# A change to a kernel

A Trainium2 kernel in raw Bass. Each change is traced through the code before it is run; then its result is given, and at the end why.

## The inputs

From the reference program:

~~~python
kernel_name = 'mk_sandwich_d1_jaxref_r4_adb6c4'
~~~

The reference program's inputs, by name, type and shape:

~~~text
L0_attn_hidden_states: float32 [4, 1024, 256]
L0_attn_attention_mask: float32 [4, 256]
L0_attn_rel_embeddings: float32 [128, 256]
L0_attn_Wq: float32 [256, 256]
L0_attn_bq: float32 [256]
L0_attn_Wk: float32 [256, 256]
L0_attn_bk: float32 [256]
L0_attn_Wv: float32 [256, 256]
L0_attn_bv: float32 [256]
L0_attn_Wo: float32 [256, 256]
L0_attn_bo: float32 [256]
L0_attn_ln_scale: float32 [256]
L0_attn_ln_bias: float32 [256]
L0_ffn_W1: float32 [8, 256, 1024]
L0_ffn_b1: float32 [8, 1024]
L0_ffn_W2: float32 [8, 1024, 256]
L0_ffn_b2: float32 [8, 256]
L0_ffn_Wr: float32 [256, 8]
L0_ffn_br: float32 [8]
~~~

## The kernel

This version passes the check below. Parts that the changes do not touch are left out, as marked.

~~~python
from contextlib import ExitStack
import numpy as np
import concourse.bass as bass
from concourse import mybir
from concourse.alu_op_type import AluOpType as ALU
F32 = mybir.dt.float32
BF16 = mybir.dt.bfloat16
I32 = mybir.dt.int32
U32 = mybir.dt.uint32
ACT = mybir.ActivationFunctionType
AX = mybir.AxisListType
P = 128
B, S, D = 4, 1024, 256
TOK = B * S
NT = TOK // P
H, DH = 16, 16
N = B * H
QT = S // P
# ... lines 19 to 21 left out
SCALE = float(1.0 / np.sqrt(np.float32(DH * 3)))
# ... lines 23 to 26 left out
PARTS = 3
QPARTS = (0, 1, 0, 0, 1, 2)
KPARTS = (0, 1, 1, 2, 0, 0)
KROWS = len(QPARTS) * DH
XROWS = KROWS + 9
EPS, EPS_ATT = 1e-5, 1e-7
ROUND = float(1.5 * 2 ** 23)
def buckets():
    rel = np.arange(-(S - 1), S)
# ... lines 36 to 38 left out
    far = np.ceil(ratio * np.float32(mid - 1)) + mid
    return rel, np.where(a <= mid, a, far * np.sign(rel)).astype(np.int64)
def constants():
# ... lines 42 to 46 left out
    for r in range(P, S):
        assert (c2p(r), p2c(r), c2p(-r), p2c(-r)) == (right, right, left, left)
    pick = np.zeros((2, NBUCKET, 2 * P), np.float32)
    for v in range(BAND):
        for tab, r, table in ((0, P - 1 - v, c2p), (1, v - (P - 1), p2c)):
            pick[tab, table(r), v] += 1
            pick[tab, right if r >= 0 else left, v] -= 1
# ... lines 54 to 62 left out
    fold = np.zeros((P, DH), np.float32)
    fold[np.arange(P), np.arange(P) % 32 % DH] = np.arange(P) % 32 < DH
    side = np.zeros((P, 2, 8), np.float32)
    side[np.arange(P), :, np.arange(P) // DH] = 1.0
# ... lines 67 to 69 left out
def build(nc, x, Wq, bq, Wk, bk, Wv, bv, Wo, bo, rel_emb, ln_s, ln_b, W1, b1, W2, b2, Wr, br,
          c_pick, c_masks, c_fold, c_side, c_steps, out):
    ctx = ExitStack()
    with ctx:
        def sem(name):
            return ctx.enter_context(nc.semaphore(name))
# ... lines 76 to 78 left out
        split_d = dram("split_d", [2, PARTS, N * DH, S], BF16)
        far_d = dram("far_d", [2, 2, N, PARTS, S], BF16)
        v_d = dram("v_d", [N, S, DH])
        pick_d = dram("pick_d", [2, PARTS, N * DH, 2 * P], BF16)
        skew_d = dram("skew_d", [2, 2, QT, P * W3 + 2 * P])
        posT_d = dram("posT_d", [P, 2 * 2 * 8])
        ctx_d = dram("ctx_d", [N, S, DH])
# ... lines 86 to 89 left out
        spread(nc, sem, Wk, bk, rel_emb, c_pick, c_masks, c_side, pick_d, skew_d, xs_d, posT_d)
        project(nc, sem, x, Wq, bq, Wk, bk, Wv, bv, c_masks, posT_d, xn_d, split_d, far_d, v_d)
        attend(nc, sem, c_masks, c_fold, split_d, far_d, v_d, pick_d, skew_d, ctx_d)
# ... lines 93 to 101 left out
def view(t, offset, dims):
    return bass.AP(tensor=t, offset=offset, ap=dims)
class Stages:
# ... lines 105 to 108 left out
    def before(self, step):
        return step * len(self.names) + 1
def spread(nc, sem, Wk, bk, rel_emb, c_pick, c_masks, c_side, pick_d, skew_d, xs_d, posT_d):
    with ExitStack() as ctx:
        def sb(name, shape, dt=F32):
            return ctx.enter_context(nc.sbuf_tensor("s_" + name, shape, dt))
        def ps(name, shape):
            return ctx.enter_context(nc.psum_tensor("s_" + name, shape, F32))
# ... lines 117 to 128 left out
        part = sb("part", [P, PARTS, 2, 2, 2 * P], BF16)
# ... lines 130 to 136 left out
        def _(sp):
# ... lines 138 to 145 left out
            for i in range(2):
                for j in range(2):
                    for t in range(QT):
# ... lines 149 to 154 left out
            for b in range(B):
                for tab in range(2):
                    for n in range(PARTS):
                        sp.dma_start(pick_d[tab, n, b * D:(b + 1) * D, :].rearrange("(c p) v -> p c v", p=P),
                                     part[:, n, tab, :, :]).then_inc(stored, 16)
            sp.dma_start(posT_d[:, :], far_w[:, :, :, :].rearrange("p c s h -> p (c s h)")).then_inc(stored, 16)
            sp.wait_ge(stored, 16 * (4 * QT + ET + B * 2 * PARTS + 1))
        @block.tensor
        def _(pe):
# ... lines 164 to 173 left out
            for c in range(2):
                nc.tensor.transpose(posT_ps[:, c, :], pos[:, c * P:(c + 1) * P], ident)
                for tab in range(2):
                    last = nc.tensor.matmul(pick_ps[:, tab, c, :], pos[:, c * P:(c + 1) * P], pick[:, tab, :],
# ... lines 178 to 180 left out
        def _(act):
# ... lines 182 to 187 left out
            for tab in range(2):
                last = nc.scalar.copy(pick32[:, tab, :, :], pick_ps[:, tab, :, :])
            last.then_inc(act_made, 1)
            act.wait_ge(act_made, 4)
            nc.scalar.copy(part[:, 0, :, :, :], pick32[:, :, :, :]).then_inc(act_made, 1)
            act.wait_ge(dve_made, 3)
            nc.scalar.copy(part[:, 1, :, :, :], rest[:, :, :, :]).then_inc(act_made, 1)
        @block.vector
        def _(dve):
# ... lines 197 to 204 left out
            nc.vector.tensor_tensor(rest[:, :, :, :], pick32[:, :, :, :], part[:, 0, :, :, :], ALU.subtract).then_inc(dve_made, 1)
            dve.wait_ge(act_made, 6)
            nc.vector.tensor_tensor(part[:, 2, :, :, :], rest[:, :, :, :], part[:, 1, :, :, :], ALU.subtract).then_inc(dve_made, 1)
def project(nc, sem, x, Wq, bq, Wk, bk, Wv, bv, c_masks, posT_d, xn_d, split_d, far_d, v_d):
    G = 512
    GT = G // P
    with ExitStack() as ctx:
        def sb(name, shape, dt=F32):
            return ctx.enter_context(nc.sbuf_tensor("p_" + name, shape, dt))
        def ps(name, shape):
            return ctx.enter_context(nc.psum_tensor("p_" + name, shape, F32))
# ... lines 216 to 226 left out
        part = sb("part", [P, PARTS, 4, G], BF16)
        far32, far_rest = sb("far32", [16, 4, G]), sb("far_rest", [16, 4, G])
        far_part = sb("far_part", [16, PARTS, 4, G], BF16)
# ... lines 230 to 234 left out
        pe_s = Stages(sem("p_pe"), "turned", "qk", "v", "far")
        act_s = Stages(sem("p_act"), "root", "xT", "hi", "mid", "far32", "far_hi", "far_mid")
        dve_s = Stages(sem("p_dve"), "stats", "moments", "eps", "inverse", "normal", "qk", "v", "rest", "lo",
                       "far_rest", "far_lo")
        STORES = 1 + 2 * 2 * PARTS + 2 * 2 * 2 * PARTS + H
# ... lines 240 to 244 left out
        def _(sp):
            loads = [(wq[:, :, :], Wq.rearrange("(k p) n -> p k n", p=P)),
# ... lines 247 to 250 left out
                     (bv_b[:, :], view(bv.tensor, 0, [[0, P], [1, D]])),
# ... lines 252 to 256 left out
            with sp.Fori(0, B) as b:
                for g in range(2):
                    step = b * 2 + g
                    row = b * S + g * G
                    hold(sp, dve_s.sem, dve_s.before(step))
                    sp.dma_start(xt[:, :, :], view(x.tensor, row * D, [[D, P], [P * D, GT], [1, D]])).then_inc(xin, 16)
                    hold(sp, dve_s.sem, dve_s.after(step, "normal"))
                    sp.dma_start(view(xn_d, row * D, [[D, P], [P * D, GT], [1, D]]), xn[:, :, :]).then_inc(stored, 16)
                    hold(sp, dve_s.sem, dve_s.after(step, "v"))
                    for h in range(H):
                        sp.dma_start(view(v_d, (b * (H * S) + (h * S + g * G)) * DH, [[DH, P], [P * DH, GT], [1, DH]]),
                                     v32[:, :, h * DH:(h + 1) * DH]).then_inc(stored, 16)
                    hold(sp, dve_s.sem, dve_s.after(step, "lo"))
                    for m in range(4):
                        for n in range(PARTS):
                            at = ((m // 2 * PARTS + n) * (N * DH) + m % 2 * P) * S + g * G
                            sp.dma_start(view(split_d, b * (D * S) + at, [[S, P], [1, G]]), part[:, n, m, :]).then_inc(stored, 16)
                    hold(sp, dve_s.sem, dve_s.after(step, "far_lo"))
                    for m in range(4):
                        for s in range(2):
                            for n in range(PARTS):
                                at = (((m // 2 * 2 + s) * N + m % 2 * 8) * PARTS + n) * S + g * G
                                sp.dma_start(view(far_d, b * (H * PARTS * S) + at, [[PARTS * S, 8], [1, G]]),
# ... lines 280 to 282 left out
        def _(dve):
            dve.sem_inc(dve_s.sem, 1)
            dve.wait_ge(loaded, 16 * 8)
            with dve.Fori(0, TOK // G) as step:
# ... lines 287 to 299 left out
                nc.vector.reciprocal(rstd[:, :], std[:, :]).then_inc(s.sem, 1)
                dve.wait_ge(s.sem, s.after(step, "inverse"))
# ... lines 302 to 314 left out
                nc.vector.tensor_tensor(rest[:, :, :], qk32[:, :, :], part[:, 0, :, :], ALU.subtract).then_inc(s.sem, 1)
                dve.wait_ge(act_s.sem, act_s.after(step, "mid"))
                nc.vector.tensor_tensor(part[:, 2, :, :], rest[:, :, :], part[:, 1, :, :], ALU.subtract).then_inc(s.sem, 1)
# ... lines 318 to 323 left out
        def _(act):
            act.sem_inc(act_s.sem, 1)
            with act.Fori(0, TOK // G) as step:
# ... lines 327 to 329 left out
                act.wait_ge(pe_s.sem, pe_s.after(step, "turned"))
                nc.scalar.copy(xT[:, :, :], tr[:, :, :]).then_inc(s.sem, 1)
                act.wait_ge(dve_s.sem, dve_s.after(step, "qk"))
                nc.scalar.copy(part[:, 0, :, :], qk32[:, :, :]).then_inc(s.sem, 1)
                act.wait_ge(dve_s.sem, dve_s.after(step, "rest"))
                nc.scalar.copy(part[:, 1, :, :], rest[:, :, :]).then_inc(s.sem, 1)
                act.wait_ge(pe_s.sem, pe_s.after(step, "far"))
                nc.scalar.copy(far32[:, :, :], big[0:16, :, :]).then_inc(s.sem, 1)
                act.wait_ge(s.sem, s.after(step, "far32"))
                nc.scalar.copy(far_part[:, 0, :, :], far32[:, :, :]).then_inc(s.sem, 1)
                act.wait_ge(dve_s.sem, dve_s.after(step, "far_rest"))
                nc.scalar.copy(far_part[:, 1, :, :], far_rest[:, :, :]).then_inc(s.sem, 1)
        @block.tensor
        def _(pe):
            pe.sem_inc(pe_s.sem, 1)
            pe.wait_ge(loaded, 16 * 8)
            with pe.Fori(0, TOK // G) as step:
                s = pe_s
                pe.wait_ge(dve_s.sem, dve_s.after(step, "normal"))
                for t in range(GT):
                    for k in range(2):
                        last = nc.tensor.transpose(tr[:, k, t * P:(t + 1) * P], xn[:, t, k * P:(k + 1) * P], masks[:, 4, :])
                last.then_inc(s.sem, 1)
                pe.wait_ge(act_s.sem, act_s.after(step, "xT"))
                for m in range(4):
                    w = (wq, wk)[m // 2]
                    for k in range(2):
                        last = nc.tensor.matmul(big[:, m, :], w[:, k, m % 2 * P:(m % 2 + 1) * P], xT[:, k, :],
                                                start=(k == 0), stop=(k == 1))
                last.then_inc(s.sem, 1)
                for t in range(GT):
                    for k in range(2):
                        last = nc.tensor.matmul(v_ps[:, t, :], xT[:, k, t * P:(t + 1) * P], wv[:, k, :],
                                                start=(k == 0), stop=(k == 1))
                last.then_inc(s.sem, 1)
                pe.wait_ge(dve_s.sem, dve_s.after(step, "qk"))
                for m in range(4):
                    last = nc.tensor.matmul(big[0:16, m, :], far_w[:, m % 2, :], qk32[:, m, :], start=True, stop=True)
                last.then_inc(s.sem, 1)
def attend(nc, sem, c_masks, c_fold, split_d, far_d, v_d, pick_d, skew_d, ctx_d):
    SLOT = P * W3 + 2 * P
    HATS = 18
    BUFS = 4
    with ExitStack() as ctx:
        def sb(name, shape, dt=F32):
            return ctx.enter_context(nc.sbuf_tensor("t_" + name, shape, dt))
        masks = sb("masks", [P, 5, P])
        fold = sb("fold", [P, DH])
        ones = sb("ones", [9, S], BF16)
        zeros = sb("zeros", [9, S], BF16)
        keys = [sb(f"keys{i}", [XROWS, S], BF16) for i in range(BUFS)]
        after = [sb(f"after{i}", [XROWS, S], BF16) for i in range(BUFS)]
        before = [sb(f"before{i}", [XROWS, S], BF16) for i in range(BUFS)]
        rows = [sb(f"rows{i}", [KROWS, 2, 2 * P], BF16) for i in range(BUFS)]
        vals = [sb(f"vals{i}", [P, QT, 32]) for i in range(2)]
        table = sb("table", [P, 2, 4, 2, 2 * P])
        side = [sb(f"side{i}", [P, 2, QT]) for i in range(2)]
        near = [sb(f"near{i}", [P, 2, QT, W3]) for i in range(2)]
        bent = sb("bent", [P, 4, P])
        probs = sb("probs", [P, 2, S])
        probsT = sb("probsT", [P, 2, QT, 4 * P])
# ... lines 391 to 397 stand in the diff
        scores_ps = [ctx.enter_context(nc.psum_tensor(f"t_scores{i}", [P, S], F32)) for i in range(2)]
        table_ps = ctx.enter_context(nc.psum_tensor("t_table_ps", [P, 2, 2 * P], F32))
        turn_ps = [ctx.enter_context(nc.psum_tensor(f"t_turn{i}", [P, 4, P], F32)) for i in range(2)]
        sum_ps = ctx.enter_context(nc.psum_tensor("t_sum_ps", [P, 4 * P], F32))
        held = sem("t_held")
        const_in, set_up, rows_set = sem("t_const_in"), sem("t_set_up"), sem("t_rows_set")
        hats_in = [sem(f"t_hats_in{q}") for q in range(BUFS)]
        vals_in = sem("t_vals_in")
        table_made, table_kept = sem("t_table_made"), sem("t_table_kept")
        side_kept, bend_made, bent_in = sem("t_side_kept"), sem("t_bend_made"), sem("t_bent_in")
        skew_out = sem("t_skew_out")
        skew_in = [[sem(f"t_skew_in{i}{h}") for h in range(2)] for i in range(2)]
        scored, seen, shifted, expd = (sem("t_scored"), sem("t_seen"),
                                               sem("t_shifted"), sem("t_expd"))
        turned = [sem("t_turned0"), sem("t_turned1")]
        kept = [sem("t_kept0"), sem("t_kept1")]
        summed, sum_kept, folded, inverted, ctx_made, ctx_out = (
            sem("t_summed"), sem("t_sum_kept"), sem("t_folded"), sem("t_inverted"), sem("t_ctx_made"),
            sem("t_ctx_out"))
        def hold(eng, semaphore, value):
            eng.wait_ge(semaphore, value)
            eng.sem_inc(held, 1)
        block = ctx.enter_context(nc.Block())
        def units(eng, unit):
            for q in range(BUFS):
                unit(0, q)
            with eng.Fori(1, N // BUFS - 1) as k:
                for q in range(BUFS):
                    unit(k, q)
            for q in range(BUFS):
                unit(N // BUFS - 1, q)
        def below(k, q, count):
            return isinstance(k, int) and BUFS * k + q < count
        def within(k, q):
            return not isinstance(k, int) or BUFS * k + q < N
        def window(t):
            lo, hi = max(t - 1, 0), min(t + 2, QT)
# ... lines 435 to 443 stand in the diff
                    pairs = ((0, 1), (1, 2), (0, 0)) if keys_side else ((0, 1), (0, 0), (1, 2))
                    for j, (a, b) in enumerate(pairs):
                        sp.dma_start(dst[2 * DH * j:2 * DH * (j + 1)],
# ... lines 447 to 465 stand in the diff
                    hold(sp, summed, n * 2 - 2)
                sp.dma_start(vals[q % 2][:, :, 0:DH], view(v_d, n * (S * DH), [[DH, P], [P * DH, QT], [1, DH]])
                             ).then_inc(vals_in, 16)
            def skew_write(k, q, h):
                n, i = k * BUFS + q, q % 2
                hold(sp, table_kept, n * 8 + (4 * h + 4))
                if not below(k, q, 2):
                    hold(sp, skew_in[i][h], k * 64 + q // 2 * 32)
                for tab in range(2):
                    at = ((i * 2 + tab) * QT + 4 * h) * SLOT
                    sp.dma_start(view(skew_d, at + 1, [[W3, P], [SLOT, 4], [1, BAND]]),
                                 table[:, h, :, tab, 0:BAND]).then_inc(skew_out, 16)
            def skew_read(k, q, h):
                n, i = k * BUFS + q, q % 2
                if not below(k, q, 2):
                    hold(sp, scored, n * 8 - 8)
                    hold(sp, shifted, n * 8 - 8)
                hold(sp, skew_out, n * 64 + (h + 1) * 32)
                for tab in range(2):
                    at = ((i * 2 + tab) * QT + 4 * h) * SLOT
                    sp.dma_start(near[i][:, tab, 4 * h:4 * h + 4, :],
                                 view(skew_d, at, [[W3 - 1, P], [SLOT, 4], [1, W3]])).then_inc(skew_in[i][h], 16)
            def store(n, i):
                hold(sp, ctx_made, n * 2 + 2)
                sp.dma_start(view(ctx_d, n * (S * DH), [[DH, P], [P * DH, QT], [1, DH]]),
                             made[i][:, :, :]).then_inc(ctx_out, 16)
            sp.dma_start(masks[:, :, :], c_masks).then_inc(const_in, 16)
            sp.dma_start(fold[:, :], c_fold).then_inc(const_in, 16)
            hold(sp, set_up, 2)
            for i in range(BUFS):
                sp.dma_start(keys[i][KROWS + 6:XROWS, :], ones[0:3, :]).then_inc(rows_set, 16)
                sp.dma_start(after[i][KROWS:KROWS + 3, :], zeros[0:3, :]).then_inc(rows_set, 16)
                sp.dma_start(after[i][KROWS + 3:KROWS + 6, :], ones[0:3, :]).then_inc(rows_set, 16)
# ... lines 499 to 505 stand in the diff
                skew_read(0, 0, h)
            def unit(k, q):
# ... lines 508 to 516 stand in the diff
                if within(k, q + 1):
                    skew_write(k, q + 1, 1)
                    skew_read(k, q + 1, 1)
            units(sp, unit)
            store(N - 1, 1)
            hold(sp, ctx_out, N * 16)
        @block.tensor
        def _(pe):
            ident = masks[:, 4, :]
            def make_table(k, q, u):
                n, buf = k * BUFS + q, q % BUFS
                if u == 0:
                    pe.wait_ge(hats_in[buf], k * (HATS * 16) + (q // BUFS + 1) * (HATS * 16))
                if not (below(k, q, 1) and u == 0):
                    pe.wait_ge(table_kept, n * 8 + u)
                nc.tensor.matmul(table_ps[:, 0, :], after[buf][0:KROWS, u * P:(u + 1) * P], rows[buf][:, 0, :],
                                 start=True, stop=False)
                nc.tensor.matmul(table_ps[:, 1, :], keys[buf][0:KROWS, u * P:(u + 1) * P], rows[buf][:, 1, :],
                                 start=False, stop=True).then_inc(table_made, 1)
            def score(n, buf, t, first):
                i = buf % 2
                if not (first and t < 2):
                    pe.wait_ge(expd, n * 8 + (t - 1))
                ps = scores_ps[t % 2]
                lo, hi, _, _ = window(t)
                edge = (t + 1) * P
                cuts = sorted({0, 512, S, edge})
                for a, z in zip(cuts[:-1], cuts[1:]):
                    q = after[buf] if z <= edge else before[buf]
                    more = any(j * P // 512 == a // 512 for j in range(lo, hi))
                    nc.tensor.matmul(ps[:, a:z], q[:, t * P:(t + 1) * P], keys[buf][:, a:z],
                                     start=a % 512 == 0, stop=z % 512 == 0 and not more)
                pe.wait_ge(bent_in, n * 2 + (1 if t < 3 else 2))
                for j in range(lo, hi):
                    final = nc.tensor.matmul(ps[:, j * P:(j + 1) * P],
                                             near[i][:, 1, j, (t - j + 1) * P:(t - j + 2) * P], ident,
                                             start=False, stop=(j == hi - 1 or (j + 1) * P == 512), is_transpose=True)
                final.then_inc(scored, 1)
            def turn(n, t, first):
                pe.wait_ge(expd, n * 8 + (t + 1))
                for h in range(2):
                    if not (first and t == 0):
                        pe.wait_ge(kept[h], n * 8 + t)
                    for j in range(4):
                        final = nc.tensor.transpose(turn_ps[h][:, j, :], probs[:, t % 2, (4 * h + j) * P:(4 * h + j + 1) * P], ident)
                    final.then_inc(turned[h], 1)
            def weigh(n, i, half, first):
                if half == 0:
                    pe.wait_ge(vals_in, n * 16 + 16)
                for h in range(2):
                    pe.wait_ge(kept[h], n * 8 + (4 * half + 4))
                if not (first and half == 0):
                    pe.wait_ge(ctx_made, n * 2 + half)
                for j in range(QT):
                    g = j % 4 * 32
                    final = nc.tensor.matmul(sum_ps[g:g + 32, :], vals[i][:, j, :], probsT[:, half, j, :],
                                             start=(j < 4), stop=(j >= 4), skip_group_check=True)
                final.then_inc(summed, 1)
            def add_groups(n, half):
                pe.wait_ge(sum_kept, n * 2 + (half + 1))
                for q in range(4):
                    final = nc.tensor.matmul(sum_ps[:, q * DH:(q + 1) * DH], sumT[:, q * P:(q + 1) * P], fold[:, :],
                                             start=True, stop=True)
                final.then_inc(folded, 1)
            pe.wait_ge(const_in, 32)
            pe.wait_ge(rows_set, 16 * 5 * BUFS)
            pe.wait_ge(set_up, 4)
            for j in range(QT + 4):
                make_table(0, j // QT, j % QT)
# ... lines 586 to 609 stand in the diff
        def _(dve):
            def row_max(n, i, t, first):
                ps = scores_ps[t % 2]
                lo, hi, a, z = window(t)
                dve.wait_ge(bent_in, n * 2 + (1 if t < 4 else 2))
                dve.wait_ge(scored, n * 8 + (t + 1))
                many = 1
                for u, v in ((0, lo * P), (hi * P, S)):
                    if v > u:
                        nc.vector.tensor_reduce(most[:, t % 2, many:many + 1], ps[:, u:v], AX.X, ALU.max)
                        many += 1
                nc.vector.tensor_tensor_reduce(ps[:, lo * P:hi * P], ps[:, lo * P:hi * P], near[i][:, 0, t, a:z],
                                               1.0, -3.0e38, ALU.add, ALU.max, accum_out=most[:, t % 2, 0:1]
                                               ).then_inc(seen, 1)
                dve.wait_ge(seen, n * 8 + (t + 1))
                nc.vector.tensor_scalar(scaled[:, t % 2, 0:many], most[:, t % 2, 0:many], -SCALE, None, ALU.mult, ALU.min,
                                        accum_out=shift[:, t % 2:t % 2 + 1]).then_inc(shifted, 1)
            def keep(n, t, first):
                dve.wait_ge(turned[0], n * 8 + (t + 1))
                if not (first and t < 4):
                    dve.wait_ge(summed, n * 2 + (t // 4 - 1))
# ... lines 631 to 637 stand in the diff
                    dve.wait_ge(ctx_out, n * 16 - 16)
                nc.vector.tensor_tensor(made[i][:, 4 * half:4 * half + 4, :],
                                        sum_ps[:, 0:4 * DH].rearrange("p (q d) -> p q d", q=4),
                                        inverse[:, half, :].unsqueeze(2).to_broadcast([P, 4, DH]),
                                        ALU.mult).then_inc(ctx_made, 1)
            nc.vector.memset(ones[:, :], 1.0).then_inc(set_up, 1)
            nc.vector.memset(zeros[:, :], 0.0).then_inc(set_up, 1)
            for i in range(2):
                nc.vector.memset(vals[i][:, :, DH:32], 0.0).then_inc(set_up, 1)
            def unit(k, q):
# ... lines 648 to 663 stand in the diff
            def keep_table(k, q, u):
                n = k * BUFS + q
                act.wait_ge(table_made, n * 8 + (u + 1))
                if u % 4 == 0 and not below(k, q, 1):
                    h = u // 4
# ... lines 669 to 682 stand in the diff
                    act.wait_ge(summed, n * 2 + (t // 4 - 1))
                nc.scalar.copy(probsT[:, t // 4, 4:8, t % 4 * P:(t % 4 + 1) * P], turn_ps[1][:, :, :]).then_inc(kept[1], 1)
            def keep_sum(n, half, first):
                act.wait_ge(summed, n * 2 + (half + 1))
                if not (first and half == 0):
                    act.wait_ge(folded, n * 2 + half)
                nc.scalar.copy(sumT[:, :], sum_ps[:, :]).then_inc(sum_kept, 1)
# ... lines 690 to 711 stand in the diff
            def bend(k, q):
                n, i = k * BUFS + q, q % 2
                for h in range(2):
                    pool.wait_ge(table_kept, n * 8 + (4 * h + 4))
                    column = table[:, h, :, :, BAND]
                    nc.gpsimd.tensor_tensor(side[i][:, :, 4 * h:4 * h + 4].rearrange("p a t -> p t a"),
                                            column, masks[:, 3, 0:8].rearrange("p (t a) -> p t a", a=2),
                                            ALU.mult).then_inc(side_kept, 1)
                    pool.wait_ge(side_kept, n * 2 + (h + 1))
                    pool.wait_ge(skew_in[i][h], k * 64 + (q // 2 + 1) * 32)
                    pool.wait_ge(bent_in, n * 2 + h)
                    for tab in range(2):
                        nc.gpsimd.tensor_tensor(bent[:, :, :], masks[:, tab, :].unsqueeze(1).to_broadcast([P, 4, P]),
                                                side[i][:, tab, 4 * h:4 * h + 4].unsqueeze(2).to_broadcast([P, 4, P]),
                                                ALU.mult).then_inc(bend_made, 1)
                        pool.wait_ge(bend_made, n * 6 + (3 * h + 2 * tab + 1))
                        diag = near[i][:, tab, 4 * h:4 * h + 4, P:2 * P]
                        nc.gpsimd.tensor_tensor(diag, diag, bent[:, :, :], ALU.add
                                                ).then_inc((bend_made, bent_in)[tab], 1)
                        if tab == 0:
                            pool.wait_ge(bend_made, n * 6 + (3 * h + 2))
            pool.wait_ge(const_in, 32)
            bend(0, 0)
            def unit(k, q):
                if within(k, q + 1):
                    bend(k, q + 1)
            units(pool, unit)
def mix(nc, sem, x, xn_d, ctx_d, Wo, bo, ln_s, ln_b, Wr, br, c_masks, c_steps, x2_d, xf_d, sort_d, expert_d):
    with ExitStack() as ctx:
        def sb(name, shape, dt=F32):
            return ctx.enter_context(nc.sbuf_tensor("m_" + name, shape, dt))
        def ps(name, shape):
            return ctx.enter_context(nc.psum_tensor("m_" + name, shape, F32))
        wo, wr = sb("wo", [P, 2, D]), sb("wr", [P, 2, E])
        bo_b, ls_b, lb_b, br_b = sb("bo_b", [P, D]), sb("ls_b", [P, D]), sb("lb_b", [P, D]), sb("br_b", [P, E])
        masks, steps = sb("masks", [P, 5, P]), sb("steps", [P, ET + 8])
        ctx_in, xt, xn = sb("ctx_in", [P, H, DH]), sb("xt", [P, D]), sb("xn", [P, D])
        turned, xfT = sb("turned", [P, 2, P]), sb("xfT", [P, 2, P])
        y0, y1, y2, y3, y4, y5, y6, x2, xf = (sb(f"y{i}", [P, D]) for i in range(9))
        logits, top, index = sb("logits", [P, E]), sb("top", [P, E]), sb("index", [P, E], U32)
        choice = sb("choice", [P, NT])
        turn_ps, out_ps, logit_ps = ps("turn_ps", [P, 4, P]), ps("out_ps", [P, 512]), ps("logit_ps", [P, 512])
        before_ps, count_ps = ps("before_ps", [P, 512]), ps("count_ps", [P, 512])
        held = sem("m_held")
        loaded, tile_in, stored = sem("m_loaded"), sem("m_tile_in"), sem("m_stored")
        norms = [[sb(f"{w}{i}", [P, n]) for w, n in (("stats", 6), ("mv", 2), ("var", 1), ("root", 1), ("inv", 1))]
                 for i in range(3)]
        norm_stages = [f"{w}{i}" for i in range(3) for w in ("stats", "mv", "var", "inv", "out")]
        dve_s = Stages(sem("m_dve"), "residual", "bias", *norm_stages[:5], "scaled", "shifted", *norm_stages[5:10],
                       "x2", *norm_stages[10:], "logits", "top", "index", "choice")
        act_s = Stages(sem("m_act"), "turned", "root0", "root1", "root2", "xfT")
        pe_s = Stages(sem("m_pe"), "turned", "out", "xfT", "logits")
        SORTED = 21
        sorting = sem("m_sorting")
        sorted_pe = sem("m_sorted_pe")
        def hold(eng, semaphore, value):
            eng.wait_ge(semaphore, value)
            eng.sem_inc(held, 1)
        block = ctx.enter_context(nc.Block())
        hot = sb("hot", [P, NT, E])
        scan = [sb(f"scan{i}", [P, NT, E]) for i in range(2)]
# ... lines 773 to 780 left out
        def _(sp):
            def row(src, n):
                return view(src.tensor, 0, [[0, P], [1, n]])
# ... lines 784 to 791 left out
            with sp.Fori(0, B) as b:
                for q in range(QT):
                    step = b * QT + q
                    row0 = b * S + q * P
                    hold(sp, dve_s.sem, dve_s.before(step))
                    sp.dma_start(ctx_in[:, :, :], view(ctx_d, b * (H * S * DH) + q * P * DH,
                                                       [[DH, P], [S * DH, H], [1, DH]])).then_inc(tile_in, 16)
                    sp.dma_start(xt[:, :], view(x.tensor, row0 * D, [[D, P], [1, D]])).then_inc(tile_in, 16)
                    sp.dma_start(xn[:, :], view(xn_d, row0 * D, [[D, P], [1, D]])).then_inc(tile_in, 16)
                    hold(sp, dve_s.sem, dve_s.after(step, "out2"))
                    sp.dma_start(view(x2_d, row0 * D, [[D, P], [1, D]]), x2[:, :]).then_inc(stored, 16)
                    sp.dma_start(view(xf_d, row0 * D, [[D, P], [1, D]]), xf[:, :]).then_inc(stored, 16)
# ... lines 804 to 808 left out
        def _(dve):
# ... lines 810 to 812 left out
            with dve.Fori(0, NT) as step:
                def own(name):
                    dve.wait_ge(s.sem, s.after(step, name))
                def norm(i, src, dst, eps):
# ... lines 817 to 824 left out
                    nc.vector.reciprocal(inv[:, :], root[:, :]).then_inc(s.sem, 1)
# ... lines 826 to 860 left out
            dve.wait_ge(s.sem, s.before(NT))
# ... lines 862 to 911 left out
        def _(pe):
# ... lines 913 to 915 left out
            with pe.Fori(0, NT) as step:
                pe.wait_ge(tile_in, step * 48 + 48)
                pe.wait_ge(act_s.sem, act_s.before(step))
# ... lines 919 to 979 left out
def dispatch(nc, sem, xf_d, sort_d, xs_d):
    with ExitStack() as ctx:
        place = ctx.enter_context(nc.sbuf_tensor("d_place", [P, NT], I32))
        rows = [ctx.enter_context(nc.sbuf_tensor(f"d_rows{i}", [P, D], F32)) for i in range(4)]
# ... lines 984 to 987 left out
        def _(sp):
            sp.dma_start(place[:, :], sort_d[:, :]).then_inc(loaded, 16)
            for t in range(NT):
                if t >= 4:
                    sp.wait_ge(sent[t % 4], 16 * (t // 4))
                sp.dma_start(rows[t % 4][:, :], xf_d[t * P:(t + 1) * P, :]).then_inc(row_in[t % 4], 16)
        @block.gpsimd
        def _(pool):
            pool.wait_ge(loaded, 16)
            for t in range(NT):
                pool.wait_ge(row_in[t % 4], 16 * (t // 4 + 1))
                nc.gpsimd.indirect_dma_start(xs_d[:, :], bass.IndirectOffsetOnAxis(ap=place[:, t:t + 1], axis=0),
                                             rows[t % 4][:, :], None).then_inc(sent[t % 4], 16)
            for i in range(4):
                pool.wait_ge(sent[i], 16 * (NT // 4))
def experts(nc, sem, W1, b1, W2, c_masks, expert_d, total_d, xs_d, ys_d):
    KC = HID // P
    with ExitStack() as ctx:
        def sb(name, shape, dt=F32):
            return ctx.enter_context(nc.sbuf_tensor("e_" + name, shape, dt))
        def ps(name, shape):
            return ctx.enter_context(nc.psum_tensor("e_" + name, shape, F32))
        masks = sb("masks", [P, 5, P])
        total = sb("total", [1, D])
# ... lines 1012 to 1039 left out
        def _(sp):
            sp.dma_start(masks[:, :, :], c_masks).then_inc(loaded, 16)
            sp.dma_start(total[:, :], total_d[:, :]).then_inc(loaded, 16)
            sp.dma_start(expert[:, :], expert_d[:, :]).then_inc(loaded, 16)
            hold(sp, loaded, 48)
            def load(s, k, i, first):
# ... lines 1046 to 1048 left out
                sp.dma_start(w1[i][:, :, :], view(W1.tensor, e * (D * HID), [[HID, P], [P * HID, 2], [1, HID]])).then_inc(tile_in[i], 16)
                sp.dma_start(w2[i][:, :, :], view(W2.tensor, e * (HID * D), [[D, P], [P * D, KC], [1, D]])).then_inc(tile_in[i], 16)
                sp.dma_start(bias[i][:, :], view(b1.tensor, e * HID, [[1, P], [P, KC]]),
                             allow_slow_non_contiguous=True).then_inc(tile_in[i], 16)
                sp.dma_start(xs[i][:, :], view(xs_d, s * (P * D), [[D, P], [1, D]])).then_inc(tile_in[i], 16)
            steps(sp, load)
        @block.scalar
        def _(act):
            def step(s, k, i, first):
# ... lines 1058 to 1066 left out
                act.dma_start(view(ys_d, s * (P * D), [[D, P], [1, D]]), ys[:, i, :]).then_inc(stored[i], 16)
# ... lines 1068 to 1088 left out
        def _(pe):
            pe.wait_ge(loaded, 48)
            def step(s, k, i, first):
# ... lines 1092 to 1110 left out
                nc.tensor.matmul(out_ps[i][:, 0:D], masks[0:1, 3, :], total[:, :], start=False, stop=True).then_inc(out_made, 1)
            steps(pe, step)
def finish(nc, sem, x2_d, sort_d, ys_d, out):
    with ExitStack() as ctx:
        def sb(name, shape, dt=F32):
            return ctx.enter_context(nc.sbuf_tensor("f_" + name, shape, dt))
# ... lines 1117 to 1127 left out
        def _(sp):
            sp.dma_start(place[:, :], sort_d[:, :]).then_inc(loaded, 16)
            for t in range(NT):
                if t >= NB:
                    sp.wait_ge(dve_s.sem, dve_s.before(t - NB + 1))
                sp.dma_start(x2[:, t % NB, :], x2_d[t * P:(t + 1) * P, :]).then_inc(x2_in[t % NB], 16)
        @block.gpsimd
        def _(pool):
            pool.wait_ge(loaded, 16)
            for t in range(NT):
                if t >= NB:
                    pool.wait_ge(dve_s.sem, dve_s.before(t - NB + 1))
# ... lines 1140 to 1142 left out
        def _(dve):
            dve.sem_inc(dve_s.sem, 1)
            s = dve_s
            for t in range(NT):
# ... lines 1147 to 1154 left out
                nc.vector.reciprocal(inv[:, i, :], root[:, i, :]).then_inc(s.sem, 1)
# ... lines 1156 to 1175 left out
def kernel(**inputs):
# ... lines 1177 to 1192 left out
    return r.results[0]["out_0_dram"].reshape(B, S, D)
~~~

## The check

Each version is built for the chip and then run in the instruction-level simulator with its race detector on. The run must end, and the outputs must be finite and agree with the reference within bounds. A version can fail by a data race, a semaphore race, a deadlock, NaN or inf, wrong values, a read of memory that it has not written, or a refusal by the build. The simulator fills memory that was never written with NaN and refuses most reads of bytes that still belong to an earlier tile.

## Change 1, to the kernel above

~~~diff
--- before.py
+++ after.py
@@ -391,7 +391,7 @@
         most = sb("most", [P, 2, 3])
         scaled = sb("scaled", [P, 2, 3])
         shift = sb("shift", [P, 2])
-        total = sb("total", [P, 2, 4])
+        total = sb("total", [P, 2, 2, 4])
         inverse = sb("inverse", [P, 2, 4])
         sumT = sb("sumT", [P, 4 * P])
         made = [sb(f"made{i}", [P, QT, DH]) for i in range(2)]
@@ -435,9 +435,9 @@
             return lo, hi, (lo - t + 1) * P, (hi - t + 1) * P
         @block.sync
         def _(sp):
-            def load_unit(k, q):
+            def load_unit(k, q, some):
                 n, buf = k * BUFS + q, q % BUFS
-                if not below(k, q, BUFS):
+                if some == 0 and not below(k, q, BUFS):
                     hold(sp, scored, n * 8 - 24)
                     hold(sp, table_made, n * 8 - 24)
                 def stack(dst, tensor, at, part, wide, keys_side):
@@ -447,19 +447,21 @@
                                      view(tensor, at + a * part, [[(b - a) * part, 2], [wide, DH], [1, wide]])
                                      ).then_inc(hats_in[buf], 16)
                 part, far, wide = N * DH * S, N * PARTS * S, 2 * P
-                stack(keys[buf], split_d, n * (DH * S) + PARTS * part, part, S, True)
-                stack(after[buf], split_d, n * (DH * S), part, S, False)
-                stack(before[buf], split_d, n * (DH * S), part, S, False)
-                sp.dma_start(keys[buf][KROWS:KROWS + 6, :],
-                             view(far_d, n * (PARTS * S) + 2 * far, [[far, 2], [S, PARTS], [1, S]])
-                             ).then_inc(hats_in[buf], 16)
-                sp.dma_start(after[buf][KROWS + 6:XROWS, :],
-                             view(far_d, n * (PARTS * S) + far, [[S, PARTS], [1, S]])).then_inc(hats_in[buf], 16)
-                sp.dma_start(before[buf][KROWS + 6:XROWS, :],
-                             view(far_d, n * (PARTS * S), [[S, PARTS], [1, S]])).then_inc(hats_in[buf], 16)
-                part = N * DH * wide
-                for tab in range(2):
-                    stack(rows[buf][:, tab, :], pick_d, n * (DH * wide) + tab * (PARTS * part), part, wide, tab == 0)
+                if some == 0:
+                    stack(keys[buf], split_d, n * (DH * S) + PARTS * part, part, S, True)
+                    stack(after[buf], split_d, n * (DH * S), part, S, False)
+                    sp.dma_start(keys[buf][KROWS:KROWS + 6, :],
+                                 view(far_d, n * (PARTS * S) + 2 * far, [[far, 2], [S, PARTS], [1, S]])
+                                 ).then_inc(hats_in[buf], 16)
+                else:
+                    stack(before[buf], split_d, n * (DH * S), part, S, False)
+                    sp.dma_start(after[buf][KROWS + 6:XROWS, :],
+                                 view(far_d, n * (PARTS * S) + far, [[S, PARTS], [1, S]])).then_inc(hats_in[buf], 16)
+                    sp.dma_start(before[buf][KROWS + 6:XROWS, :],
+                                 view(far_d, n * (PARTS * S), [[S, PARTS], [1, S]])).then_inc(hats_in[buf], 16)
+                    part = N * DH * wide
+                    for tab in range(2):
+                        stack(rows[buf][:, tab, :], pick_d, n * (DH * wide) + tab * (PARTS * part), part, wide, tab == 0)
             def load_vals(k, q):
                 n = k * BUFS + q
                 if not below(k, q, 2):
@@ -499,7 +501,8 @@
                 sp.dma_start(before[i][KROWS:KROWS + 3, :], ones[0:3, :]).then_inc(rows_set, 16)
                 sp.dma_start(before[i][KROWS + 3:KROWS + 6, :], zeros[0:3, :]).then_inc(rows_set, 16)
             for n in range(BUFS - 1):
-                load_unit(0, n)
+                for some in range(2):
+                    load_unit(0, n, some)
             load_vals(0, 0)
             for h in range(2):
                 skew_write(0, 0, h)
@@ -508,9 +511,12 @@
                 if within(k, q + 1):
                     skew_write(k, q + 1, 0)
                 if within(k, q + 3):
-                    load_unit(k, q + 3)
+                    load_unit(k, q + 3, 0)
                 if within(k, q + 1):
                     skew_read(k, q + 1, 0)
+                if within(k, q + 3):
+                    load_unit(k, q + 3, 1)
+                if within(k, q + 1):
                     load_vals(k, q + 1)
                 if not below(k, q, 1):
                     store(k * BUFS + (q - 1), (q - 1) % 2)
@@ -586,24 +592,25 @@
             def unit(k, q):
                 n, i, first = k * BUFS + q, q % 2, below(k, q, 1)
                 for t in range(QT):
+                    score(n, q, t, first)
+                    if t == 3 and not first:
+                        add_groups(n - 1, 1)
+                    if t == 7:
+                        add_groups(n, 0)
+                    if t >= 2:
+                        turn(n, t - 2, first)
+                    elif not first:
+                        turn(n - 1, QT - 2 + t, False)
                     ahead = q + 1 + t // 4
                     if within(k, ahead):
                         make_table(k, ahead, (t + 4) % QT)
-                    score(n, q, t, first)
-                    if t > 0:
-                        turn(n, t - 1, first)
-                    elif not first:
-                        turn(n - 1, QT - 1, False)
-                    if t == 1 and not first:
+                    if t == 2 and not first:
                         weigh(n - 1, 1 - i, 1, False)
-                    if t == 2 and not first:
-                        add_groups(n - 1, 1)
-                    if t == 5:
+                    if t == 6:
                         weigh(n, i, 0, first)
-                    if t == 6:
-                        add_groups(n, 0)
             units(pe, unit)
-            turn(N - 1, QT - 1, False)
+            for t in (QT - 2, QT - 1):
+                turn(N - 1, t, False)
             weigh(N - 1, 1, 1, False)
             add_groups(N - 1, 1)
         @block.vector
@@ -631,7 +638,7 @@
                 nc.vector.tensor_copy(probsT[:, t // 4, 0:4, t % 4 * P:(t % 4 + 1) * P],
                                       turn_ps[0][:, :, :]).then_inc(kept[0], 1)
             def divide(n, i, half, early):
-                nc.vector.reciprocal(inverse[:, half, :], total[:, half, :]).then_inc(inverted, 1)
+                nc.vector.reciprocal(inverse[:, half, :], total[:, i, half, :]).then_inc(inverted, 1)
                 dve.wait_ge(inverted, n * 2 + (half + 1))
                 dve.wait_ge(folded, n * 2 + (half + 1))
                 if not early:
@@ -648,16 +655,17 @@
                 n, i, first = k * BUFS + q, q % 2, below(k, q, 1)
                 for t in range(QT):
                     row_max(n, i, t, first)
-                    if t > 0:
-                        keep(n, t - 1, first)
+                    if t >= 2:
+                        keep(n, t - 2, first)
                     elif not first:
-                        keep(n - 1, QT - 1, False)
-                    if t == 2 and not first:
+                        keep(n - 1, QT - 2 + t, False)
+                    if t == 3 and not first:
                         divide(n - 1, 1 - i, 1, below(k, q, 3))
-                    if t == 6:
+                    if t == 7:
                         divide(n, i, 0, below(k, q, 2))
             units(dve, unit)
-            keep(N - 1, QT - 1, False)
+            for t in (QT - 2, QT - 1):
+                keep(N - 1, t, False)
             divide(N - 1, 1, 1, False)
         @block.scalar
         def _(act):
@@ -669,14 +677,14 @@
                     act.wait_ge(skew_out, (n * 2 + (h - 1)) * 32)
                     act.wait_ge(side_kept, n * 2 + (h - 1))
                 nc.scalar.copy(table[:, u // 4, u % 4, :, :], table_ps[:, :, :]).then_inc(table_kept, 1)
-            def exponent(n, t, first):
+            def exponent(n, t, i, early):
                 act.wait_ge(shifted, n * 8 + (t + 1))
-                if not (first and t < 2):
+                if not (isinstance(n, int) and n == 0 and t < 2):
                     act.wait_ge(turned[1], n * 8 + (t - 1))
-                if t % 4 == 0 and not (first and t < 4):
-                    act.wait_ge(ctx_made, n * 2 + (t // 4 - 1))
+                if t % 4 == 0 and not early:
+                    act.wait_ge(ctx_made, n * 2 + (t // 4 - 3))
                 nc.scalar.activation(probs[:, t % 2, :], scores_ps[t % 2][:, :], ACT.Exp, bias=shift[:, t % 2:t % 2 + 1],
-                                     scale=SCALE, accum_out=total[:, t // 4, t % 4:t % 4 + 1]).then_inc(expd, 1)
+                                     scale=SCALE, accum_out=total[:, i, t // 4, t % 4:t % 4 + 1]).then_inc(expd, 1)
             def keep(n, t, first):
                 act.wait_ge(turned[1], n * 8 + (t + 1))
                 if not (first and t < 4):
@@ -690,22 +698,23 @@
             for j in range(QT + 4):
                 keep_table(0, j // QT, j % QT)
             def unit(k, q):
-                n, first = k * BUFS + q, below(k, q, 1)
+                n, i, first = k * BUFS + q, q % 2, below(k, q, 1)
                 for t in range(QT):
+                    exponent(n, t, i, below(k, q, 2))
+                    if t == 3 and not first:
+                        keep_sum(n - 1, 1, False)
+                    if t == 7:
+                        keep_sum(n, 0, first)
+                    if t >= 2:
+                        keep(n, t - 2, first)
+                    elif not first:
+                        keep(n - 1, QT - 2 + t, False)
                     ahead = q + 1 + t // 4
                     if within(k, ahead):
                         keep_table(k, ahead, (t + 4) % QT)
-                    if t > 0:
-                        keep(n, t - 1, first)
-                    elif not first:
-                        keep(n - 1, QT - 1, False)
-                    exponent(n, t, first)
-                    if t == 1 and not first:
-                        keep_sum(n - 1, 1, False)
-                    if t == 5:
-                        keep_sum(n, 0, first)
             units(act, unit)
-            keep(N - 1, QT - 1, False)
+            for t in (QT - 2, QT - 1):
+                keep(N - 1, t, False)
             keep_sum(N - 1, 1, False)
         @block.gpsimd
         def _(pool):
~~~

### Trace

1. The hunks in order.
 - `total` grows from [P,2,4] to [P,2,2,4].
 - `load_unit` takes `some`; its 18 loads are divided between two calls. Buffers: keys, after, before, rows; semaphore `hats_in[buf]`.
 - The SP prologue calls both parts; in SP `unit`, part 1 moves after `skew_read`.
 - PE `unit`: score comes first, turn lags by two tiles, weigh moves to t = 2 and 6, add_groups to t = 3 and 7, make_table comes later. The tail has two turns.
 - `divide` reads `total[:, i, half, :]`.
 - DVE `unit`: keep lags by two, divide moves to t = 3 and 7.
 - `exponent` has a new signature, first-use tests, and a `ctx_made` threshold of `n * 2 + (t // 4 - 3)`.
 - ACT `unit`: exponent comes first, keep_sum moves to t = 3 and 7, keep lags by two, keep_table is last.

2. Does the split of `load_unit` still give `HATS * 16` = 288? Part 0 issues 3 + 3 + 1 = 7 DMAs. Part 1 issues 3 + 1 + 1 + 6 = 11. The total is 18, and 18 * 16 = 288, equal to the `hats_in` wait. In part 1 `part` is still N * DH * S for `before`, and becomes N * DH * wide only ahead of the rows. Addresses are unchanged.

3. Does part 1 overwrite a live buffer, since it has no hold? At SP unit n it loads unit n+3, into the buffer of unit n-1. Part 0 earlier on the same queue waited for `scored` >= 8(n+3) - 24 = 8n and `table_made` >= 8n. Unit n-1 is then wholly scored and its tables are made. SP passes those waits before issuing part 1, so it is covered. For n = 4 the values are 32 and 32. Units 0 to 3 load into fresh buffers.

4. `total` slots: exponent(n, half) overwrites what divide(n-2, half) read. That divide brings `ctx_made` to 2(n-2) + half + 1 = 2n + half - 3, exactly the new threshold. For n = 2 and t = 0 it is 1; for n = 63 and t = 4 it is 124. Units 0 and 1 have `early` true and use fresh slots. The accumulator columns that divide(n, half) reads come after expd and turned. This closes. The growth is 32 bytes per partition.

5. The probs slots in unit 0. `exponent` for t < 2 skips the wait. For t >= 2 it runs `act.wait_ge(turned[1], n * 8 + (t - 1))`, so t = 2 needs 1, meaning turn(0,0). PE issues turn(0,0) at its step 2, after score(0,2), which needs `expd` >= 1. ACT did exponent(0,0) at its step 0, so this proceeds. Step 3: exponent(0,3) needs `turned[1]` >= 2; PE gives turn(0,1) at step 3, after score(0,3), with `expd` >= 2 already met. Slots alternate, with turn(t-2) freeing slot t % 2. There is no overlap.

6. Table order. The prologues make and keep 12 tables (unit 0 and four of unit 1). At t = 0 PE makes table 4 of unit 1 after `table_kept` >= 8 + 4 = 12. ACT keeps it at step 0. For t = 4 to 7 it is unit 2, u = 0 to 3, with `table_kept` 16 to 19. The keep comes last in each ACT step, as the make does on PE. PE step 7's score needs only `expd` >= 6, not a table of the same step. Both lists agree.

7. weigh(0, half 0) at PE step 6, after turn(0,4), waits for `kept[h]` >= 4, that is keep(0,3). DVE and ACT run keep(0,3) at step 5, after turn(0,3) at PE step 5. It proceeds; `summed` becomes 1.

8. Step 7 of unit 0 holds a new adjacency on both engines. PE order is:
`score(n, q, t, first)`, then `if t == 7: add_groups(n, 0)`, then `turn(n, t - 2, first)`.
ACT order is:
`exponent(n, t, i, below(k, q, 2))`, then `if t == 7: keep_sum(n, 0, first)`, then keep.
Can these two orders block each other? PE: score(0,7) waits for `expd` >= 6, met by exponent(0,5). It issues its matmuls. add_groups(0,0) then waits for `sum_kept` >= 0 + 1 = 1. The only increment of `sum_kept` is in `keep_sum`, on ACT, and none has run: its calls in unit 0 are at t == 7 only, since t == 3 is guarded by `not first`.

9. ACT at step 7: exponent(0,7) waits for `shifted` >= 8, which DVE row_max(0,7) supplies once score(0,7) lands. It then waits for `turned[1]` >= 0 + 6 = 6. The turns issued by PE so far are turn(0,0) to turn(0,4), at steps 2 to 6, so `turned[1]` = 5. The sixth is turn(0,5), at PE step 7, placed after add_groups(0,0).

10. The cycle is thus: add_groups(0,0) needs keep_sum(0,0); that stands behind exponent(0,7) on ACT; exponent(0,7) needs turn(0,5); that stands behind add_groups(0,0) on PE. Could PE issue the turn past its blocked wait? The Trainium skill's TensorE page says that matmuls start and complete in program order and that only LDWEIGHTS is pulled ahead. Its PSUM page calls the ScalarE queue strict FIFO, and ACT's wait likewise precedes keep_sum. No other engine increments `turned[1]` or `sum_kept`: DVE is itself stopped in keep(0,5), which wants `turned[0]` >= 6. The cycle does not depend on timing.

11. The same shape recurs at t = 3 of later units: add_groups(n-1,1) wants `sum_kept` >= 2n, while exponent(n,3) wants `turned[1]` >= 8n + 2 from turn(n,1), placed after it. Unit 0's step 7 stops first.

12. Could anything fail earlier? Up to unit 0 step 7, probs, scores_ps, turn_ps and sum_ps accesses are each separated by scored, shifted, expd, turned, kept or summed. For example, weigh writes sum_ps and its reader, keep_sum, waits for `summed` >= 1. SP's reordered loads go to fresh buffers. No race or unwritten read appears there.

13. Ranking: the PE and ACT cycle at unit 0, t = 7 is certain on every schedule and is met before any output is made. The loads and the doubled `total` are sound. The forecast is a hang with PE waiting on `sum_kept` and ACT on `turned[1]`.

Verdict before the run: it deadlocks (chance of passing: 2 in 100).

### Result

The version deadlocked.

~~~text
DeadlockException: Deadlock detected!
simulate(): machine quiescent with 25 timeline(s) still parked — deadlock:
  Core 0: ACT waits for PE, PE waits for ACT.
  The program has branches, so an instruction said to be still to come may never run.
  Core 0: ACT is stuck at I-5954 (Activation, kernel.py:686): t_turned1 (Sem136) is 5 and must be >= 6. PE I-2242 (Matmult, kernel.py:567) would add 1, but comes 12 instructions after I-2228, where PE is stuck; 90 more instructions would add to it.
  Core 0: PE is stuck at I-2228 (Matmult, kernel.py:584): t
~~~

## Trying a fix

Steps 8 to 10 found it: ACT I-5954 has `t_turned1` at 5 and needs 6; PE I-2242 would add 1 but stands behind I-2228 in `add_groups`. The message is cut at PE's semaphore. Turning first repairs both t == 7 and step 11's t == 3.

~~~diff
--- before.py
+++ after.py
@@ -594,12 +594,12 @@
                 for t in range(QT):
                     score(n, q, t, first)
+                    if t >= 2:
+                        turn(n, t - 2, first)
+                    elif not first:
+                        turn(n - 1, QT - 2 + t, False)
                     if t == 3 and not first:
                         add_groups(n - 1, 1)
                     if t == 7:
                         add_groups(n, 0)
-                    if t >= 2:
-                        turn(n, t - 2, first)
-                    elif not first:
-                        turn(n - 1, QT - 2 + t, False)
                     ahead = q + 1 + t // 4
                     if within(k, ahead):
~~~

turn(0,5) needs `expd` >= 6 and `kept` >= 5, both supplied by step 6, so `turned[1]` reaches 6, exponent(0,7) runs, and keep_sum(0,0) releases add_groups(0,0). At t == 3, turn(n,1) needs only keep(n,0). No count changes, and turn_ps and sum_ps are separate. The remaining risk is a fault that the early stop hid, in the split loads or in later units; the recounted thresholds close, so a pass is likely. Chance of passing: 89 in 100.

The patched version passed the check.

The run confirms that with turn ahead of `add_groups` the cycle is gone in unit 0 and in later units; the patched version was not run on a chip. It cures the fault and keeps the lag of two, but gives up `add_groups` ahead of turn. "turn(n,1) needs only keep(n,0)" is false: it also waits for `expd` >= 8n + 2. By the printed waits, placing both `keep_sum` calls before `exponent` would also break the cycle.

## Why change 1 failed

The rule comes from the code: no increment may stand, in its engine's program, behind a wait that depends on it. The Trainium skill's PSUM page adds that the ScalarE queue is strict FIFO. A chip would likely hang too (not run). Before the change `keep_sum` stood at t = 5, and `add_groups` at t = 6 after that step's turn.

The trace in hindsight. The forecast was right, and steps 8 to 10 decided it. Recounted: 7 + 11 = 18 loads and 288; thresholds 1 and 124 for `ctx_made`; 2n against 8n + 2 in step 11. Two clauses of step 6 are false. It says that the make comes last in each PE step, but `weigh` follows `make_table` at t = 2 and t = 6. It also says that the score of PE step 7 needs only `expd` >= 6, but `score` waits for `bent_in` >= n * 2 + 2 as well, which score(n,3) has already waited for. The order of the tables, and so the conclusion of that step, is not changed by either. The cycle of step 11 at t = 3 was never reached in the failing run; the patched version lacks it, since turn(n,1) now precedes `add_groups(n - 1, 1)`. The simulator pass leaves the split loads and the doubled `total` without complaint, which settles nothing about the chip.

To carry over. When a software pipeline across engines is given a longer lag, list one step's waits and increments in program order for all the engines that wait on one another, and check that no increment stands behind a wait that needs it, directly or through other engines. Do this at each step where an occasional stage such as `keep_sum` or `add_groups` joins the regular ones.
